# A change to a kernel

A Trainium2 kernel in Tile for eight cores. Each change is traced through the code before it is run; then its result is given, and at the end why.

## The reference

~~~python
import numpy as np
import jax
import jax.numpy as jnp
def _softmax(x, axis=-1):
    return jax.nn.softmax(x, axis=axis)
def _gelu(x):
    return jax.nn.gelu(x, approximate=True)
def _silu(x):
    return jax.nn.silu(x)
def _sigmoid(x):
    return jax.nn.sigmoid(x)
def _layernorm(x, axis=-1, eps=1e-05):
    m = jnp.mean(x, axis=axis, keepdims=True)
    v = jnp.var(x, axis=axis, keepdims=True)
    return (x - m) / jnp.sqrt(v + eps)
def _scatter_add(tgt, idx, src, axis=0):
    return tgt.at[idx].add(src)
def _segment_sum(src, seg, n):
    return jax.ops.segment_sum(src, seg, n)
kernel_name = 'mk_sandwich_d1_jaxref_r4_d23767'
def setup_float32(seed: int=0):
    np.random.seed(seed)
    _w = jnp.asarray
    def _L0_attn_setup():
        import jax, jax.numpy as jnp
        import numpy as np
        def log_g(x):
            return jnp.where(x >= 0, jnp.log(jax.nn.relu(x) + 0.5), -jax.nn.softplus(-x))
        key = jax.random.key(0)
        k1, k2, k3 = jax.random.split(key, 3)
        B, S, D = (4, 1024, 512)
        D_INNER = int(D * 1.5)
        x = jax.random.normal(k1, (B, S, D), dtype=jnp.float32)
        w_hg = jax.random.normal(k2, (D, 2 * D_INNER), dtype=jnp.float32) * D ** (-0.5)
        w_out = jax.random.normal(k3, (D_INNER, D), dtype=jnp.float32) * D_INNER ** (-0.5)
        return {'x': x, 'w_hg': w_hg, 'w_out': w_out}
    _L0_attn_in = _L0_attn_setup()
    def _L0_ffn_setup():
        import jax, jax.numpy as jnp
        import numpy as np
        NUM_EXPERTS = 8
        TOP_K = 2
        EMB = 512
        MLP = 1024
        B, S = (4, 256)
        key = jax.random.key(0)
        ks = jax.random.split(key, 5)
        scale_x = 1.0
        return {'x': jax.random.normal(ks[0], (B, S, EMB), dtype=jnp.float32), 'gate_kernel': jax.random.normal(ks[1], (EMB, NUM_EXPERTS), dtype=jnp.float32) / np.sqrt(EMB), 'w0_kernel': jax.random.normal(ks[2], (NUM_EXPERTS, EMB, MLP), dtype=jnp.float32) / np.sqrt(EMB), 'w1_kernel': jax.random.normal(ks[3], (NUM_EXPERTS, EMB, MLP), dtype=jnp.float32) / np.sqrt(EMB), 'wo_kernel': jax.random.normal(ks[4], (NUM_EXPERTS, MLP, EMB), dtype=jnp.float32) / np.sqrt(MLP)}
    _L0_ffn_in = _L0_ffn_setup()
    _d = {'L0_attn_x': _L0_attn_in['x'], 'L0_attn_w_hg': _L0_attn_in['w_hg'], 'L0_attn_w_out': _L0_attn_in['w_out'], 'L0_ffn_gate_kernel': _L0_ffn_in['gate_kernel'], 'L0_ffn_w0_kernel': _L0_ffn_in['w0_kernel'], 'L0_ffn_w1_kernel': _L0_ffn_in['w1_kernel'], 'L0_ffn_wo_kernel': _L0_ffn_in['wo_kernel']}
    _x0 = _d['L0_attn_x']
    _d['L0_attn_x'] = jax.random.normal(jax.random.fold_in(jax.random.key(0), 1), (2, 1024, 512), dtype=_x0.dtype)
    del _x0
    return _d
def reference_float32(L0_attn_x, L0_attn_w_hg, L0_attn_w_out, L0_ffn_gate_kernel, L0_ffn_w0_kernel, L0_ffn_w1_kernel, L0_ffn_wo_kernel):
    def _L0_attn_ref(x, w_hg, w_out):
        import jax, jax.numpy as jnp
        import numpy as np
        def log_g(x):
            return jnp.where(x >= 0, jnp.log(jax.nn.relu(x) + 0.5), -jax.nn.softplus(-x))
        hg = jnp.einsum('bsd,de->bse', x, w_hg)
        hidden, gate = jnp.split(hg, 2, axis=-1)
        log_coeffs = -jax.nn.softplus(gate)
        log_z = -jax.nn.softplus(-gate)
        log_values = log_z + log_g(hidden)
        a_star = jnp.cumsum(log_coeffs, axis=1)
        log_h = a_star + jax.lax.cumlogsumexp(log_values - a_star, axis=1)
        h = jnp.exp(log_h)
        out = jnp.einsum('bse,ed->bsd', h, w_out)
        return out
    def _L0_ffn_ref(x, gate_kernel, w0_kernel, w1_kernel, wo_kernel):
        import jax, jax.numpy as jnp
        import numpy as np
        NUM_EXPERTS = 8
        TOP_K = 2
        EMB = 512
        MLP = 1024
        B, S = (4, 256)
        gate_logits = jnp.einsum('bsd,de->bse', x, gate_kernel)
        top_k_weights, top_k_indices = jax.lax.top_k(gate_logits, TOP_K)
        top_k_weights = jax.nn.softmax(top_k_weights.astype(jnp.float32), axis=-1).astype(x.dtype)
        one_hot = jax.nn.one_hot(top_k_indices, NUM_EXPERTS, dtype=x.dtype)
        combine = jnp.einsum('bsk,bske->bse', top_k_weights, one_hot)
        h0 = jnp.einsum('bsd,edm->bsem', x, w0_kernel)
        h1 = jnp.einsum('bsd,edm->bsem', x, w1_kernel)
        inter = jax.nn.silu(h0) * h1
        out = jnp.einsum('bse,bsem,emd->bsd', combine, inter, wo_kernel)
        return out
    x = L0_attn_x
    x = x + _layernorm(_L0_attn_ref(_layernorm(x, axis=-1), L0_attn_w_hg, L0_attn_w_out), axis=-1)
    x = x + _layernorm(_L0_ffn_ref(_layernorm(x, axis=-1), L0_ffn_gate_kernel, L0_ffn_w0_kernel, L0_ffn_w1_kernel, L0_ffn_wo_kernel), axis=-1)
    return x
_drawn_inputs = setup_float32
def setup_float32(seed=0):
    import zlib
    import numpy as np
    out = dict(_drawn_inputs(seed))
    spreads = {}
    factors = {}
    for name, (base, spread) in spreads.items():
        noise = np.random.default_rng([zlib.crc32(name.encode()), seed]).standard_normal(out[name].shape)
        drawn = base * np.exp(spread * noise) if base else spread * noise
        out[name] = jnp.asarray(drawn.astype(out[name].dtype))
    for name, factor in factors.items():
        out[name] = (out[name] * factor).astype(out[name].dtype)
    return out
def setup_inputs():
    return {k: jnp.asarray(v).astype(jnp.bfloat16) for k, v in setup_float32(0).items()}
def reference(**inputs):
    out = reference_float32(**{k: v.astype(jnp.float32) for k, v in inputs.items()})
    return jax.tree.map(lambda v: v.astype(jnp.bfloat16), out)
~~~

## The kernel

This version passes the check below.

~~~python
import numpy as np
from concourse import dve_ops, mybir
import concourse.bass as bass
from concourse.libnrt import PhysicalAddress, get_dma_mask_from_physical, logical_to_physical_core_id
BF = mybir.dt.bfloat16
F16 = mybir.dt.float16
F32 = mybir.dt.float32
I32 = mybir.dt.int32
U32 = mybir.dt.uint32
ALU = mybir.AluOpType
ACT = mybir.ActivationFunctionType
ET = mybir.EngineType
RG = [list(range(8))]
EPS = 1e-5
DEPTH = 4
NE = 4
W = 512
BIG = 3.38e38
YW = 768
def input_shard_spec():
    return {
        "L0_attn_x": ("core_a", ("core_b", "hbm"), None),
        "L0_ffn_w0_kernel": ("hbm", None, None),
        "L0_ffn_w1_kernel": ("hbm", None, None),
        "L0_ffn_wo_kernel": ("hbm", None, None),
    }
def kernel(tc, ins, outs):
    nc = tc.nc
    pe = nc.tensor
    x_in = ins["L0_attn_x"]
    whg_in = ins["L0_attn_w_hg"]
    wout_in = ins["L0_attn_w_out"]
    g_in = ins["L0_ffn_gate_kernel"]
    w0_in, w1_in, wo_in = ins["L0_ffn_w0_kernel"], ins["L0_ffn_w1_kernel"], ins["L0_ffn_wo_kernel"]
    out = outs[0]
    ctab = np.zeros((8, 20), np.float32)
    for c in range(8):
        for s in range(8):
            m = 1.0 if (s // 4 == c // 4 and s % 4 < c % 4) else 0.0
            ctab[c, s] = m
            ctab[c, 8 + s] = 1.0 - m
        ctab[c, 16:20] = NE * (c % 2) + np.arange(NE)
    ctab_t = nc.inline_tensor(ctab, name="ctab")
    sb_cm = tc.sbuf_pool(name="sb", bufs=1)
    sb = sb_cm.__enter__()
    at_cm = tc.sbuf_pool(name="at", bufs=1)
    ps_cm = tc.psum_pool(name="ps", bufs=1)
    ps = ps_cm.__enter__()
    at = at_cm.__enter__()
    chain = []
    def load(dst, src):
        d = nc.sync.dma_start(out=dst, in_=src)
        if len(chain) >= DEPTH:
            tc.add_manual_dep(d.ins, chain[-DEPTH].ins.name, mybir.DependencyInfo(mybir.DependencyClass.Sync, mybir.DependencyReason.DATA), reason="pace")
        chain.append(d)
    x_sb = sb.tile([128, 2, 512], BF, name="x_sb")
    nc.sync.dma_start(out=x_sb[:, 0], in_=x_in[0, 0:128])
    nc.scalar.dma_start(out=x_sb[:, 1], in_=x_in[0, 128:256])
    whg = at.tile([128, 4, 1536], BF, name="whg")
    whg_v = whg_in.rearrange("(k p) e -> p k e", p=128)
    for lo in (0, 384):
        nc.sync.dma_start(out=whg[:, :, lo:lo + 384], in_=whg_v[:, :, lo:lo + 384])
        nc.sync.dma_start(out=whg[:, :, 768 + lo:1152 + lo], in_=whg_v[:, :, 768 + lo:1152 + lo])
    wout = at.tile([128, 6, 512], BF, name="wout")
    nc.sync.dma_start(out=wout[:], in_=wout_in.rearrange("(k p) d -> p k d", p=128))
    gk = sb.tile([128, 4, 8], BF, name="gk")
    nc.sync.dma_start(out=gk[:], in_=g_in.rearrange("(k p) e -> p k e", p=128))
    pid = nc.sync.partition_id()
    cm = sb.tile([128, 20], F32, name="cm")
    nc.sync.dma_start(out=cm[:], in_=ctab_t[bass.ds(pid, 1), :].to_broadcast([128, 20]))
    wts, walls = [], []
    for e in range(NE):
        wall = sb.tile([128, 24, 512], BF, name=f"wall_{e}")
        walls.append(wall)
        w0 = wall[:, 0:8].rearrange("p (k a) m -> p k (a m)", a=2)
        w1 = wall[:, 8:16].rearrange("p (k a) m -> p k (a m)", a=2)
        wo = wall[:, 16:24]
        for dst, srcw in ((w0, w0_in[e]), (w1, w1_in[e]), (wo, wo_in[e])):
            n = dst.shape[1]
            sv = srcw.rearrange("(k p) m -> p k m", p=128)
            for q in range(4):
                load(dst[:, q * n // 4:(q + 1) * n // 4], sv[:, q * n // 4:(q + 1) * n // 4])
        wts.append((w0, w1, wo))
    hb = [ps.tile([128, 512], F32, name=f"hb{i}") for i in range(4)]
    yb = [ps.tile([128, 512], F32, name=f"yb{i}") for i in range(2)]
    G = ps.tile([128, 512], F32, name="G")
    CP = ps.tile([128, 512], F32, name="CP")
    H0 = CP[:].bitcast(F16)[:, 0:512].rearrange("p (a b) -> p a b", a=4)
    H = [H0, yb[1][:].bitcast(F16)[:, 0:512].rearrange("p (a b) -> p a b", a=4)]
    zb = sb.tile([128, 512], BF, name="zb")
    nc.vector.memset(zb[:], 0.0)
    def warm(n, rhs):
        for _ in range(n):
            pe.matmul(hb[3][:, 0:rhs.shape[1]], zb[:, 0:128], rhs, start=True, stop=True, skip_group_check=True)
    for z in (G, CP):
        pe.matmul(z[:], zb[:, 0:128], zb[:], start=True, stop=True, skip_group_check=True)
    warm(7, zb[:])
    tiny = sb.tile([128, 1], F32, name="tiny")
    nc.vector.memset(tiny[:], 0.0)
    nc.scalar.activation(tiny[:], tiny[:], ACT.Sigmoid)
    nhalf = sb.tile([128, 1], F32, name="nhalf")
    nc.vector.memset(nhalf[:], -0.5)
    ebase = sb.tile([128, 4], F32, name="ebase")
    nc.vector.memset(ebase[:], float(np.e))
    mone = sb.tile([128, 4], F32, name="mone")
    nc.vector.memset(mone[:], -1.0)
    zeros = sb.tile([128, 256], F32, name="zeros")
    nc.vector.memset(zeros[:], 0.0)
    onesf = sb.tile([128, 9], F32, name="onesf")
    nc.vector.memset(onesf[:], 1.0)
    ones16 = sb.tile([128, 128], F16, name="ones16")
    nc.gpsimd.memset(ones16[:], 1.0)
    id16 = sb.tile([128, 128], F16, name="id16")
    nc.gpsimd.affine_select(out=id16[:], in_=ones16[:], pattern=[[-1, 128]], compare_op=ALU.is_equal, fill=0.0, base=0, channel_multiplier=1)
    ones = sb.tile([128, 128], BF, name="ones")
    nc.gpsimd.memset(ones[:], 1.0)
    tri = sb.tile([128, 128], BF, name="tri")
    nc.gpsimd.affine_select(out=tri[:], in_=ones[:], pattern=[[1, 128]], compare_op=ALU.is_gt, fill=0.0, base=0, channel_multiplier=-1)
    idb = sb.tile([128, 128], BF, name="idb")
    nc.gpsimd.affine_select(out=idb[:], in_=ones[:], pattern=[[-1, 128]], compare_op=ALU.is_equal, fill=0.0, base=0, channel_multiplier=1)
    def rstd(mv, nm):
        rs = sb.tile([128, 1], F32, name=f"rs_{nm}")
        ve = sb.tile([128, 1], F32, name=f"ve_{nm}")
        nc.vector.tensor_scalar(out=ve[:], in0=mv[:, 1:2], scalar1=EPS, scalar2=None, op0=ALU.add)
        nc.gpsimd.tensor_tensor(out=rs[:], in0=ve[:], in1=nhalf[:], op=ALU.pow)
        return rs
    def stats(srcap, nm):
        st = sb.tile([128, 6], F32, name=f"st_{nm}")
        mv = sb.tile([128, 2], F32, name=f"mv_{nm}")
        nc.vector.bn_stats(st[:], srcap)
        nc.vector.bn_aggr(mv[:], st[:])
        return mv, rstd(mv, nm)
    x1s = sb.tile([128, 2, 512], F32, name="x1s")
    x2n = sb.tile([128, 2, 512], F16, name="x2n")
    xpe = sb.tile([128, 2, 512], F16, name="xpe")
    ypo = sb.tile([128, 2, 512], BF, name="ypo")
    ype = sb.tile([128, 2, 512], BF, name="ype")
    xo = sb.tile([128, 2, 512], BF, name="xo")
    every = walls[0][:, 0:16].rearrange("p (r t) d -> p r t d", t=2)
    recv = sb.tile([48, 256], F16, name="recv")
    shift = sb.tile([128, 2], F32, name="shift")
    posm = sb.tile([128, 4, NE], F32, name="posm")
    w12 = sb.tile([128, 4, 2], F32, name="w12")
    slot = sb.tile([128, 4, 2], F32, name="slot")
    cnt_i = sb.tile([1, 16], I32, name="cnt_i")
    off_i = sb.tile([1, 16], I32, name="off_i")
    yp = [[sb.tile([128, 2, YW], BF, name=f"yp{h}{i}") for i in range(2)] for h in range(2)]
    mkz = sb.tile([128, 8, NE], BF, name="mkz")
    nc.vector.memset(mkz[:], 0.0)
    sA = sb.tile([128, 6, 9], F32, name="sA")
    sH = sb.tile([128, 6, 9], F32, name="sH")
    nc.vector.memset(sA[:], 0.0)
    nc.vector.memset(sH[:], 0.0)
    def to_pair(cc, dst, srcap, sem):
        for arm in tc.SwitchCoreId([ET.Pool], n=128):
            pa = PhysicalAddress.from_phys(arm.pa.phys ^ 1)
            cc.remote_dma(dst, srcap, remote_sem=sem, pid=pa.pnc, routing_id=pa.rid, dma_engine_mask=0xFFFF)
        cc.wait_inc(sem, 16, acquire=[dst])
    cc_cm = tc.collective(replica_groups=RG, shared_outs=[recv[:], xpe[:]], sems=3)
    cc = cc_cm.__enter__()
    xnT = at.tile([128, 4, 256], F16, name="xnT")
    for t in range(2):
        mv, rs = stats(x_sb[:, t], f"x{t}")
        xn = sb.tile([128, 512], F16, name=f"xn{t}")
        nc.vector.tensor_scalar(out=xn[:], in0=x_sb[:, t], scalar1=mv[:, 0:1], scalar2=rs[:], op0=ALU.subtract, op1=ALU.mult)
        for k in range(4):
            pe.transpose(H[t][:, k], xn[:, k * 128:(k + 1) * 128], id16[:])
        (nc.scalar.copy if t == 0 else nc.vector.tensor_copy)(xnT[:, :, t * 128:(t + 1) * 128], H[t])
    hl = at.tile([128, 6, 256], F16, name="hl")
    Ac = at.tile([128, 6, 256], F16, name="Ac")
    with tc.sbuf_pool(name="sc", bufs=3) as sc:
        A_, S_, V_ = {}, {}, {}
        def scanA(j):
            nc.vector.tensor_tensor_scan(out=Ac[:, j], data0=A_[j][:], data1=zeros[:], initial=1.0, op0=ALU.mult, op1=ALU.add)
        def scanH(j):
            nc.vector.tensor_tensor_scan(out=hl[:, j], data0=A_[j][:], data1=V_[j][:], initial=0.0, op0=ALU.mult, op1=ALU.add)
        def gv(j):
            hg, sg, g = S_[j]
            if j in VEC:
                nc.vector.scalar_tensor_tensor(out=g[:], in0=hg[:, 0], scalar=0.5, in1=sg[:, 0], op0=ALU.add, op1=ALU.max)
            v = sc.tile([128, 256], F32, name="v")
            nc.gpsimd.tensor_tensor(out=v[:], in0=g[:], in1=sg[:, 1], op=ALU.mult)
            V_[j] = v
        VEC = (0, 4, 5)
        order = {0: ["A0", "g0"], 1: ["A1", "h0"], 2: ["A2", "h1"], 3: ["A3", "h2"], 4: ["g4", "A4"], 5: ["g5", "h3", "A5", "h4", "h5"]}
        with tc.manual_schedule(engines={ET.DVE}):
            for j in range(6):
                hg = hb[j % 4][:].rearrange("p (s c) -> p s c", s=2)
                for s in range(2):
                    for k in range(4):
                        pe.matmul(hg[:, s], whg[:, k, s * 768 + j * 128:s * 768 + (j + 1) * 128], xnT[:, k], start=(k == 0), stop=(k == 3), skip_group_check=True)
                a = sc.tile([128, 256], F32, name="a", bufs=6)
                nc.scalar.activation(a[:], hg[:, 1], ACT.Sigmoid, scale=-1.0)
                A_[j] = a
                sg = sc.tile([128, 2, 256], F32, name="sg")
                g = sc.tile([128, 256], F32, name="g")
                S_[j] = (hg, sg, g)
                if j not in VEC:
                    rl = sc.tile([128, 256], F32, name="rl")
                    ng = sc.tile([128, 256], F32, name="ng")
                    nc.scalar.activation(ng[:], hg[:, 0], ACT.Relu, scale=-1.0)
                    nc.scalar.activation(rl[:], hg[:, 0], ACT.Relu)
                    nc.scalar.activation(sg[:, 1], hg[:, 1], ACT.Sigmoid)
                    nc.scalar.activation(sg[:, 0], ng[:], ACT.Sigmoid, scale=-1.0)
                    nc.gpsimd.tensor_tensor(out=g[:], in0=rl[:], in1=sg[:, 0], op=ALU.add)
                    gv(j)
                else:
                    last_a = nc.scalar.activation(sg[:], hg, ACT.Sigmoid)
                for op in order[j]:
                    {"A": scanA, "h": scanH, "g": gv}[op[0]](int(op[1]))
    pe.transpose(H0[0:6, 0], Ac[:, :, 255], id16[:])
    pe.transpose(H0[0:6, 1], hl[:, :, 255], id16[:])
    endsT = sb.tile([6, 256], F16, name="endsT")
    ecp = nc.vector.tensor_copy(endsT[:], H0[0:6, 0:2].rearrange("p a b -> p (a b)"))
    warm(12, hl[:, 5])
    inc = cc.remote_dma_broadcast_einops(recv[:], endsT[:], remote_sem=cc.sems[0], repeat="R p f -> S (R p) f")
    cc.wait_inc(cc.sems[0], inc, acquire=[recv[:]])
    def later(ins_):
        tc.add_manual_dep(ins_.ins, ecp.ins.name, mybir.DependencyInfo(mybir.DependencyClass.Sync, mybir.DependencyReason.DATA), reason="idle time")
    iota1 = sb.tile([128, 512], F16, name="iota1")
    later(nc.gpsimd.iota(iota1[:], pattern=[[1, 512]], base=1, channel_multiplier=0, allow_small_or_imprecise_dtypes=True))
    sp = nc.scalar.activation(tiny[:], tiny[:], ACT.Silu)
    tc.add_manual_dep(sp.ins, last_a.ins.name, mybir.DependencyInfo(mybir.DependencyClass.Sync, mybir.DependencyReason.DATA), reason="table")
    for q in range(4):
        yz = nc.scalar.copy(yp[q // 2][q % 2][:].rearrange("p d s -> p (d s)").rearrange("p (a b) -> p a b", b=512), zb[:].unsqueeze(1).to_broadcast([128, 3, 512]))
        tc.add_manual_dep(yz.ins, last_a.ins.name, mybir.DependencyInfo(mybir.DependencyClass.Sync, mybir.DependencyReason.DATA), reason="idle time")
    for t in range(2):
        for j in range(6):
            pe.matmul(yb[t][:], hl[:, j, t * 128:(t + 1) * 128], wout[:, j], start=(j == 0), stop=False, skip_group_check=True)
    for i in range(2):
        pe.transpose(H0[:, i, 0:48], recv[:, i * 128:(i + 1) * 128], id16[0:48, 0:48])
    for _ in range(6):
        pe.matmul(hb[3][:], recv[:, 0:128], zb[0:48, :], start=True, stop=True, skip_group_check=True)
    rv = [H0[:, i, 0:48].rearrange("p (r i) -> p i r", r=8) for i in range(2)]
    cm_m = cm[:, 0:8].unsqueeze(1).to_broadcast([128, 6, 8])
    cm_n = cm[:, 8:16].unsqueeze(1).to_broadcast([128, 6, 8])
    nc.vector.tensor_tensor(out=sA[:, :, 1:9], in0=rv[0], in1=cm_n, op=ALU.max)
    nc.vector.tensor_tensor(out=sH[:, :, 1:9], in0=rv[1], in1=cm_m, op=ALU.mult)
    hin = sb.tile([128, 6, 9], F32, name="hin")
    nc.vector.tensor_tensor_scan(out=hin[:].rearrange("p a b -> p (a b)"), data0=sA[:].rearrange("p a b -> p (a b)"), data1=sH[:].rearrange("p a b -> p (a b)"), initial=0.0, op0=ALU.mult, op1=ALU.add)
    Ah = at.tile([128, 6, 256], F16, name="Ah")
    for j in range(6):
        if True:
            nc.vector.tensor_scalar(out=Ah[:, j], in0=Ac[:, j], scalar1=hin[:, j, 8:9], scalar2=None, op0=ALU.mult)
    for t in range(2):
        for j in range(6):
            pe.matmul(yb[t][:], Ah[:, j, t * 128:(t + 1) * 128], wout[:, j], start=False, stop=(j == 5), skip_group_check=True)
    warm(14, Ah[:, 5])
    x2T = at.tile([128, 4, 4, 128], F16, name="x2T")
    lps = [hb[0][:, 0:8], hb[1][:, 0:8], hb[2][:, 0:8], G[:, 0:8]]
    def logits(t, srcap, eng):
        for k in range(4):
            pe.transpose(H[t % 2][:, k], srcap[:, k * 128:(k + 1) * 128], id16[:])
        eng(x2T[:, t], H[t % 2])
        for k in range(4):
            pe.matmul(lps[t], x2T[:, t, k], gk[:, k], start=(k == 0), stop=(k == 3), skip_group_check=True)
    def bn(t, srcap, nm):
        st = sb.tile([128, 6], F32, name=f"st_{nm}{t}")
        nc.vector.bn_stats(st[:], srcap)
        return st
    def ag(t, st, nm):
        mv = sb.tile([128, 2], F32, name=f"mv_{nm}{t}")
        nc.vector.bn_aggr(mv[:], st[:])
        return mv, rstd(mv, f"{nm}{t}")
    def resid(t, rs):
        nc.vector.scalar_tensor_tensor(out=x1s[:, t], in0=yb[t][:], scalar=rs[:], in1=x_sb[:, t], op0=ALU.mult, op1=ALU.add)
    def norm(t, mv2, rs2):
        nc.vector.tensor_scalar(out=x2n[:, t], in0=x1s[:, t], scalar1=mv2[:, 0:1], scalar2=rs2[:], op0=ALU.subtract, op1=ALU.mult)
    with tc.manual_schedule(engines={ET.DVE, ET.Pool}):
        h0 = ag(0, bn(0, yb[0][:], "o"), "o")
        h1 = ag(1, bn(1, yb[1][:], "o"), "o")
        resid(0, h0[1])
        y0 = bn(0, x1s[:, 0], "y")
        resid(1, h1[1])
        y0 = ag(0, y0, "y")
        y1 = ag(1, bn(1, x1s[:, 1], "y"), "y")
        norm(0, *y0)
        norm(1, *y1)
    to_pair(cc, xpe[:, 0], x2n[:, 0], cc.sems[1])
    to_pair(cc, xpe[:, 1], x2n[:, 1], cc.sems[2])
    for t, hh in ((0, h0), (1, h1)):
        nc.gpsimd.tensor_tensor(out=shift[:, t:t + 1], in0=hh[0][:, 0:1], in1=hh[1][:], op=ALU.mult)
    for t in range(2):
        logits(t, x2n[:, t], nc.scalar.copy)
    logits(2, xpe[:, 0], nc.scalar.copy)
    warm(8, x2n[:, 1, 0:256])
    logits(3, xpe[:, 1], nc.vector.tensor_copy)
    for _ in range(1):
        pe.matmul(hb[3][:], x2T[:, 3, 3], zb[:], start=True, stop=True, skip_group_check=True)
    mx = sb.tile([128, 4, 8], F32, name="mx")
    ix = sb.tile([128, 4, 8], U32, name="ix")
    with tc.manual_schedule(engines={ET.DVE}):
        for t in range(3):
            nc.vector.max(mx[:, t], lps[t])
        for t in range(3):
            nc.vector.max_index(ix[:, t], mx[:, t], lps[t])
        nc.vector.max(mx[:, 3], lps[3])
        nc.vector.max_index(ix[:, 3], mx[:, 3], lps[3])
    dd = sb.tile([128, 4], F32, name="dd")
    nc.gpsimd.tensor_tensor(out=dd[:], in0=mx[:, :, 1], in1=mx[:, :, 0], op=ALU.subtract)
    nc.gpsimd.tensor_tensor(out=dd[:], in0=ebase[:], in1=dd[:], op=ALU.pow)
    den = sb.tile([128, 4], F32, name="den")
    nc.gpsimd.tensor_scalar(out=den[:], in0=dd[:], scalar1=1.0, scalar2=None, op0=ALU.add)
    nc.gpsimd.tensor_tensor(out=w12[:, :, 0], in0=den[:], in1=mone[:], op=ALU.pow)
    nc.gpsimd.tensor_tensor(out=w12[:, :, 1], in0=dd[:], in1=w12[:, :, 0], op=ALU.mult)
    mjj = sb.tile([128, 4, 2, NE], BF, name="mjj")
    nc.vector.tensor_tensor(out=mjj[:], in0=cm[:, 16:20].unsqueeze(1).unsqueeze(1).to_broadcast([128, 4, 2, NE]), in1=ix[:, :, 0:2].unsqueeze(3).to_broadcast([128, 4, 2, NE]), op=ALU.is_equal)
    mk = mkz[:, 4:8]
    nc.vector.tensor_tensor(out=mk, in0=mjj[:, :, 0], in1=mjj[:, :, 1], op=ALU.add)
    rp = G[:, 32:56].rearrange("p (t e) -> p t e", t=6)
    for s_ in range(1, 5):
        pe.matmul(rp[:, 0:5], ones[:], mkz[:, 4 - s_:9 - s_], start=(s_ == 1), stop=False, skip_group_check=True)
    pe.matmul(rp[:, 0:4], tri[:], mk, start=False, stop=True, skip_group_check=True)
    for i in range(2):
        pe.matmul(rp[:, 5], ones[:], mk[:, i], start=(i == 0), stop=(i == 1), skip_group_check=True)
    for _ in range(1):
        pe.matmul(hb[3][0:32, :], mkz[:].rearrange("p a b -> p (a b)"), zb[:], start=True, stop=True, skip_group_check=True)
    nc.vector.scalar_tensor_tensor(out=posm[:], in0=rp[:, 0:4], scalar=1.0, in1=mk, op0=ALU.add, op1=ALU.mult)
    nc.vector.tensor_scalar(out=cnt_i[:, 0:4], in0=rp[0:1, 4], scalar1=1.0, scalar2=None, op0=ALU.max)
    rsb = sb.tile([128, 6, NE], F32, name="rsb")
    nc.vector.tensor_copy(rsb[:], rp)
    xt = [x2n[:, 0], x2n[:, 1], xpe[:, 0], xpe[:, 1]]
    cc_cm.__exit__(None, None, None)
    at_cm.__exit__(None, None, None)
    ff_cm = tc.sbuf_pool(name="ff", bufs=2)
    ff = ff_cm.__enter__()
    srs = {}
    def shapes(eng, first, cols, n, top, nm):
        regs = [eng.alloc_register(f"{nm}{i}") for i in range(n)]
        eng.load(regs, cnt_i[0:1, cols:cols + n])
        rs_ = [eng.shape_register(first + i) for i in range(n)]
        cs = [eng.snap(r, donate=True, min_val=1, max_val=top) for r in regs]
        for i in range(0, n, 4):
            eng.move_shape(rs_[i:i + 4], [[(1, c), (1, 1), (1, 1), (1, 1)] for c in cs[i:i + 4]])
        for i, sr in enumerate(rs_):
            srs[eng, first + i] = sr
    def dyn(eng, i, ap):
        return ap.shape_from_register(srs[eng, i])
    shapes(pe, 0, 0, 1, W, "cntp")
    shapes(nc.scalar, 0, 0, 4, W, "cnta")
    gb = [yb[0], yb[1], G, CP]
    lb = hb + [G, CP]
    lbn = [0]
    def onehot(e, t, P):
        o, i = P[t][:], iota1[:]
        if e > 0:
            o, i = dyn(nc.vector, e, o), dyn(nc.vector, e, i)
        nc.vector.tensor_scalar(out=o, in0=i, scalar1=posm[:, t, e:e + 1], scalar2=None, op0=ALU.is_equal)
    def onehots():
        return [ff.tile([128, W], BF, name=f"P{t}") for t in range(4)]
    def gather(e, P, d, xg):
        z = gb[d if e == 0 else d % 2]
        for t in range(4):
            pe.matmul(dyn(pe, e, z[:]), xt[t][:, d * 128:(d + 1) * 128], dyn(pe, e, P[t][:]), start=(t == 0), stop=(t == 3), skip_group_check=True)
        def evac():
            if d % 2 == 0:
                nc.scalar.activation(dyn(nc.scalar, e, xg[:, d]), dyn(nc.scalar, e, z[:]), ACT.Copy)
            else:
                nc.vector.tensor_copy(dyn(nc.vector, e, xg[:, d]), dyn(nc.vector, e, z[:]))
        return evac
    muls = []
    pend = []
    def flush():
        for f in pend:
            f()
        pend.clear()
    def L1(e, xg, fill):
        w0, w1, _ = wts[e]
        hT = ff.tile([128, 8, W], BF, name="hT")
        for m in range(8):
            h = [lb[lbn[0] % 6], lb[(lbn[0] + 1) % 6]]
            lbn[0] += 2
            for s, wt in ((0, w0), (1, w1)):
                for k in range(4):
                    pe.matmul(dyn(pe, e, h[s][:]), wt[:, k, m * 128:(m + 1) * 128], dyn(pe, e, xg[:, k]), start=(k == 0), stop=(k == 3), skip_group_check=True)
            sl_ = ff.tile([128, W], BF, name="sl", bufs=3)
            nc.scalar.activation(dyn(nc.scalar, e, sl_[:]), dyn(nc.scalar, e, h[0][:]), ACT.Silu)
            mul = nc.vector.custom_op(dve_ops.TENSOR_MUL_SAT, out=dyn(nc.vector, e, hT[:, m]), in0=dyn(nc.vector, e, sl_[:]), in1=dyn(nc.vector, e, h[1][:]), s0=BIG, s1=-BIG)
            muls.append(mul)
            flush()
            for f in fill.get(m, ()):
                r_ = f()
                if r_ is not None:
                    pend.append(r_)
        return hT
    def L2(e, hT, d):
        wo = wts[e][2]
        z = yb[d % 2] if e < 3 or d < 2 else (G, CP)[d - 2]
        for k in range(8):
            pe.matmul(dyn(pe, e, z[:]), wo[:, k, d * 128:(d + 1) * 128], dyn(pe, e, hT[:, k]), start=(k == 0), stop=(k == 7), skip_group_check=True)
        def evac():
            cp, off = (nc.scalar.copy, offa) if d % 2 == 0 else (nc.vector.tensor_copy, offv)
            cp(yp[1][d % 2][:, d // 2, bass.ds(off[4 + e], 256)], z[:, bass.ds(off[8 + e], 256)])
            cp(yp[0][d % 2][:, d // 2, bass.ds(off[e], 256)], z[:, 0:256])
        return evac
    P0 = onehots()
    for t in range(4):
        onehot(0, t, P0)
    shapes(nc.vector, 0, 0, 4, W, "cntv")
    xgs = [ff.tile([128, 4, W], BF, name="xg", bufs=4) for _ in range(4)]
    for d in range(4):
        gather(0, P0, d, xgs[0])()
    cx = sb.tile([128, 2, 5], F32, name="cx")
    c0 = sb.tile([128, 2, 5], F32, name="c0")
    nc.vector.memset(c0[:], 1.0)
    nc.vector.memset(c0[:, :, 0:1], 0.0)
    nc.vector.memset(cx[:], 0.0)
    nc.vector.tensor_copy(cx[:, 0, 1:5], rsb[:, 5])
    nc.vector.tensor_tensor(out=cx[:, 1, 1:5], in0=rsb[:, 4], in1=rsb[:, 5], op=ALU.subtract)
    incl = sb.tile([128, 2, 5], F32, name="incl")
    nc.vector.tensor_tensor_scan(out=incl[:].rearrange("p a b -> p (a b)"), data0=c0[:].rearrange("p a b -> p (a b)"), data1=cx[:].rearrange("p a b -> p (a b)"), initial=0.0, op0=ALU.mult, op1=ALU.add)
    nc.vector.tensor_copy(off_i[:, 0:8].rearrange("p (a b) -> p a b", a=2), incl[0:1, :, 0:4])
    nc.vector.tensor_copy(off_i[:, 8:12], rsb[0:1, 5])
    fl = sb.tile([1, 2], F32, name="fl")
    nc.vector.tensor_tensor(out=fl[:, 0:1], in0=incl[0:1, 0, 4:5], in1=incl[0:1, 1, 4:5], op=ALU.max)
    nc.vector.tensor_scalar(out=fl[:, 1:2], in0=fl[:, 0:1], scalar1=384.0, scalar2=511.0, op0=ALU.is_gt, op1=ALU.mult)
    nc.vector.tensor_scalar(out=cnt_i[:, 4:5], in0=fl[:, 1:2], scalar1=1.0, scalar2=None, op0=ALU.add)
    nc.vector.tensor_scalar(out=cnt_i[:, 5:6], in0=fl[:, 1:2], scalar1=127.0 / 511.0, scalar2=1.0, op0=ALU.mult, op1=ALU.add)
    gs = sb.tile([128, 4, NE], F32, name="gs")
    nc.vector.scalar_tensor_tensor(out=gs[:, 0:2], in0=rsb[:, 0:2], scalar=1.0, in1=incl[:, 0, 0:4].unsqueeze(1).to_broadcast([128, 2, NE]), op0=ALU.add, op1=ALU.add)
    bB = sb.tile([128, NE], F32, name="bB")
    nc.vector.tensor_tensor(out=bB[:], in0=incl[:, 1, 0:4], in1=rsb[:, 5], op=ALU.subtract)
    nc.vector.scalar_tensor_tensor(out=gs[:, 2:4], in0=rsb[:, 2:4], scalar=1.0, in1=bB[:].unsqueeze(1).to_broadcast([128, 2, NE]), op0=ALU.add, op1=ALU.add)
    gm = sb.tile([128, 4, 2, NE], F32, name="gm")
    nc.vector.tensor_tensor(out=gm[:], in0=gs[:].unsqueeze(2).to_broadcast([128, 4, 2, NE]), in1=mjj[:], op=ALU.mult)
    nc.vector.reduce_sum(slot[:].unsqueeze(3), gm[:], axis=mybir.AxisListType.X)
    def offsets(eng, cols, n, top, nm):
        rg = [eng.alloc_register(f"{nm}{e}") for e in range(n)]
        eng.load(rg, off_i[0:1, cols:cols + n])
        return [eng.snap(r, donate=True, min_val=0, max_val=top[i // 4]) for i, r in enumerate(rg)]
    offa = offsets(nc.scalar, 0, 12, (512, 512, 256), "offa")
    offv = offsets(nc.vector, 0, 12, (512, 512, 256), "offv")
    C = ff.tile([128, 4, 4, 128], F16, name="C", bufs=1)
    pas = {}
    def cmat(t):
        pa = ff.tile([128, 512], F16, name="pa", bufs=4)
        pb = ff.tile([128, 512], F16, name="pb", bufs=4)
        for j, q in enumerate((pa, pb)):
            nc.vector.tensor_scalar(out=q[:], in0=iota1[:], scalar1=slot[:, t, j:j + 1], scalar2=w12[:, t, j:j + 1], op0=ALU.is_equal, op1=ALU.mult)
        nc.gpsimd.tensor_tensor(out=pa[:], in0=pa[:], in1=pb[:], op=ALU.add)
        pas[t] = pa
    def ctrans(t):
        z = yb[t % 2]
        for q in range(4):
            pe.matmul(z[:, q * 128:(q + 1) * 128], pas[t][:, q * 128:(q + 1) * 128], idb[:], start=True, stop=True, skip_group_check=True)
        return lambda: (nc.scalar.copy if t % 2 == 0 else nc.vector.tensor_copy)(C[:, t].rearrange("p a b -> p (a b)"), z[:])
    hts = []
    shapes(pe, 1, 1, 5, W, "cntq")
    shapes(nc.vector, 4, 4, 1, W, "widv")
    Ps = [P0, onehots(), None, None]
    for t in range(4):
        onehot(1, t, Ps[1])
    ysl = walls[1][:, 0:8].rearrange("p (h s) d -> p h s d", h=2)
    acc = [z[:] for z in hb]
    def ytrans(h, sl, z):
        for d in range(4):
            o, i = z[:, d * 128:(d + 1) * 128], idb[:]
            if sl == 3:
                o, i = dyn(pe, 5, o), dyn(pe, 5, i)
            pe.matmul(o, yp[h][d % 2][:, d // 2, sl * 128:(sl + 1) * 128], i, start=True, stop=True, skip_group_check=True)
        if sl == 3:
            nc.vector.tensor_copy(dyn(nc.vector, 4, ysl[:, h, sl]), dyn(nc.vector, 4, z[:]))
        else:
            (nc.scalar.copy if sl % 2 == 0 else nc.vector.tensor_copy)(ysl[:, h, sl], z[:])
    def combine(t):
        for sl in range(4):
            o, r = acc[t], ysl[:, t // 2, sl]
            if sl == 3:
                o, r = dyn(pe, 4, o), dyn(pe, 4, r)
            pe.matmul(o, C[:, t, sl], r, start=(sl == 0), stop=False, skip_group_check=True)
    def idadd(t):
        pe.matmul(acc[t], idb[:], ype[:, t], start=False, stop=True, skip_group_check=True)
    with tc.manual_schedule(engines={ET.PE, ET.DVE, ET.Activation}):
        for e in range(4):
            fill = {m: [] for m in range(8)}
            if e < 3:
                for d in range(4):
                    fill[d + (3 if e == 0 else 0)].append(lambda e=e, d=d: gather(e + 1, Ps[e + 1], d, xgs[e + 1]))
            if e > 0:
                for d in range(4):
                    fill[d + (0 if e == 3 else 4)].append(lambda e=e, d=d: L2(e - 1, hts[e - 1], d))
            if e < 2:
                Ps[e + 2] = onehots()
                for t in range(4):
                    fill[4 + t].append(lambda e=e, t=t: onehot(e + 2, t, Ps[e + 2]))
            if e == 2:
                c2_cm = tc.collective(replica_groups=RG, shared_outs=[ype[:], walls[0][:]], sems=10)
                c2 = c2_cm.__enter__()
                for t in range(4):
                    fill[2 * t].append(lambda t=t: cmat((t + 2) % 4))
            if e == 3:
                for t in range(4):
                    fill[4 + t].append(lambda t=t: ctrans((t + 2) % 4))
            hts.append(L1(e, xgs[e], fill))
        flush()
        for d in range(4):
            L2(3, hts[3], d)()
        for sl in range(4):
            ytrans(1, sl, (hb[0], hb[1], yb[0], yb[1])[sl])
        combine(2)
        nc.scalar.copy(ypo[:, 0], acc[2])
        for sl in range(4):
            ytrans(0, sl, (G, CP, yb[0], yb[1])[sl])
        combine(0)
        combine(3)
        nc.scalar.copy(ypo[:, 1], acc[3])
    to_pair(c2, ype[:, 0], ypo[:, 0], c2.sems[0])
    to_pair(c2, ype[:, 1], ypo[:, 1], c2.sems[1])
    with tc.manual_schedule(engines={ET.PE}):
        idadd(0)
        combine(1)
        idadd(1)
    ov = out.rearrange("b (q t p) d -> p (b q) t d", t=2, p=128)
    with tc.manual_schedule(engines={ET.DVE}):
        fs_, nbs, x2s = [], [], []
        def fnb(t):
            nb = sb.tile([128, 1], F32, name=f"nb{t}")
            nc.vector.scalar_tensor_tensor(out=nb[:], in0=fs_[t][0][:, 0:1], scalar=fs_[t][1][:], in1=shift[:, t:t + 1], op0=ALU.mult, op1=ALU.add)
            nbs.append(nb)
        def fx2(t):
            x2 = ff.tile([128, 512], F32, name="x2")
            nc.vector.scalar_tensor_tensor(out=x2[:], in0=acc[t], scalar=fs_[t][1][:], in1=x1s[:, t], op0=ALU.mult, op1=ALU.add)
            x2s.append(x2)
        def fxo(t):
            nc.vector.tensor_scalar(out=xo[:, t], in0=x2s[t][:], scalar1=nbs[t][:], scalar2=None, op0=ALU.subtract)
        for t in range(2):
            fs_.append(ag(t, bn(t, acc[t], "f"), "f"))
            fnb(t)
            fx2(t)
            fxo(t)
    for t in range(2):
        for arm in tc.SwitchCoreId([ET.Pool, ET.SP, ET.Activation], n=512):
            lgc = arm.logical
            r = lgc % 8
            par = arm.pa.node_id & 1
            phys = [logical_to_physical_core_id(lgc - r + q, par, trn_type="TRN2") for q in range(8)]
            bits = [bin(get_dma_mask_from_physical(phys[q], phys[0])).count("1") for q in range(1, 8)]
            if r:
                pa_ = PhysicalAddress.from_phys(phys[0], node_id=arm.pa.node_id)
                c2.remote_dma(every[:, r, t], xo[:, t], remote_sem=c2.sems[2 + 4 * t + r // 2], pid=pa_.pnc, routing_id=pa_.rid, dma_engine_mask=get_dma_mask_from_physical(arm.pa.phys, phys[0]))
            else:
                nc.sync.dma_start(out=ov[:, 0, t], in_=xo[:, t])
                for q in range(4):
                    lo = max(2 * q, 1)
                    c2.wait_inc(c2.sems[2 + 4 * t + q], sum(bits[lo - 1:2 * q + 1]), acquire=[every[:, lo:2 * q + 2, t]])
                    (nc.sync if q < 2 else nc.scalar).dma_start(out=ov[:, lo:2 * q + 2, t], in_=every[:, lo:2 * q + 2, t])
    c2_cm.__exit__(None, None, None)
    ff_cm.__exit__(None, None, None)
    ps_cm.__exit__(None, None, None)
    sb_cm.__exit__(None, None, None)
~~~

## The check

Each version is built for the chip and then run in the instruction-level simulator with its race detector on. The run must end, and the outputs must be finite and agree with the reference within bounds. A version can fail by a data race, a semaphore race, a deadlock, NaN or inf, wrong values, a read of memory that it has not written, or a refusal by the build. The simulator fills memory that was never written with NaN and refuses most reads of bytes that still belong to an earlier tile. Tile gives a tile its slot at its first write; tiles of one tag take their slots in the order in which the code first writes them, while other ready work may be reordered; a deadlock over slots is found when the kernel is built. The race detector takes semaphore waits and drains, with what follows from them, as order. Queue order serves between TensorE's matmuls and transposes, except in the row-tile case below; on another engine it does not order a compute instruction's write after an earlier compute instruction's read, whatever the distance. It also counts as data races, when nothing orders them, two engines on one PSUM bank and 32-partition quadrant, reads included; two matmuls from different row tiles of one tiling mode into one bank and quadrant; and two Pool instructions in which different Q7 cores both read or both write the same 16 partitions, the cores being counted from each operand's start partition. A wait on an engine's compute instruction covers its earlier compute instructions. Most reads of SBUF or PSUM bytes last written under another tensor's name are refused, padding included.

## Change 1, to the kernel above

~~~diff
--- before.py
+++ after.py
@@ -138,6 +138,8 @@
     xo = sb.tile([128, 2, 512], BF, name="xo")
     every = walls[0][:, 0:16].rearrange("p (r t) d -> p r t d", t=2)
     recv = sb.tile([48, 256], F16, name="recv")
+    lgm = sb.tile([128, 2, 8], F32, name="lgm")
+    lgo = sb.tile([128, 2, 8], F32, name="lgo")
     shift = sb.tile([128, 2], F32, name="shift")
     posm = sb.tile([128, 4, NE], F32, name="posm")
     w12 = sb.tile([128, 4, 2], F32, name="w12")
@@ -156,7 +158,7 @@
             pa = PhysicalAddress.from_phys(arm.pa.phys ^ 1)
             cc.remote_dma(dst, srcap, remote_sem=sem, pid=pa.pnc, routing_id=pa.rid, dma_engine_mask=0xFFFF)
         cc.wait_inc(sem, 16, acquire=[dst])
-    cc_cm = tc.collective(replica_groups=RG, shared_outs=[recv[:], xpe[:]], sems=3)
+    cc_cm = tc.collective(replica_groups=RG, shared_outs=[recv[:], xpe[:], lgo[:]], sems=4)
     cc = cc_cm.__enter__()
     xnT = at.tile([128, 4, 256], F16, name="xnT")
     for t in range(2):
@@ -246,14 +248,17 @@
         for j in range(6):
             pe.matmul(yb[t][:], Ah[:, j, t * 128:(t + 1) * 128], wout[:, j], start=False, stop=(j == 5), skip_group_check=True)
     warm(14, Ah[:, 5])
-    x2T = at.tile([128, 4, 4, 128], F16, name="x2T")
-    lps = [hb[0][:, 0:8], hb[1][:, 0:8], hb[2][:, 0:8], G[:, 0:8]]
-    def logits(t, srcap, eng):
+    x2T = at.tile([128, 2, 4, 128], F16, name="x2T")
+    TB = [z[:].bitcast(F16)[:, 0:256].rearrange("p (a b) -> p a b", a=2) for z in (CP, G, hb[0], hb[1])]
+    def logits(t):
+        lp = (hb[2], yb[0])[t][:, 0:8]
+        for h in range(2):
+            for k in range(2):
+                pe.transpose(TB[2 * t + h][:, k], x2n[:, t, (2 * h + k) * 128:(2 * h + k + 1) * 128], id16[:])
+            (nc.scalar.copy if h == 0 else nc.vector.tensor_copy)(x2T[:, t, 2 * h:2 * h + 2], TB[2 * t + h])
         for k in range(4):
-            pe.transpose(H[t % 2][:, k], srcap[:, k * 128:(k + 1) * 128], id16[:])
-        eng(x2T[:, t], H[t % 2])
-        for k in range(4):
-            pe.matmul(lps[t], x2T[:, t, k], gk[:, k], start=(k == 0), stop=(k == 3), skip_group_check=True)
+            pe.matmul(lp, x2T[:, t, k], gk[:, k], start=(k == 0), stop=(k == 3), skip_group_check=True)
+        nc.scalar.copy(lgm[:, t], lp)
     def bn(t, srcap, nm):
         st = sb.tile([128, 6], F32, name=f"st_{nm}{t}")
         nc.vector.bn_stats(st[:], srcap)
@@ -281,21 +286,15 @@
     for t, hh in ((0, h0), (1, h1)):
         nc.gpsimd.tensor_tensor(out=shift[:, t:t + 1], in0=hh[0][:, 0:1], in1=hh[1][:], op=ALU.mult)
     for t in range(2):
-        logits(t, x2n[:, t], nc.scalar.copy)
-    logits(2, xpe[:, 0], nc.scalar.copy)
-    warm(8, x2n[:, 1, 0:256])
-    logits(3, xpe[:, 1], nc.vector.tensor_copy)
-    for _ in range(1):
-        pe.matmul(hb[3][:], x2T[:, 3, 3], zb[:], start=True, stop=True, skip_group_check=True)
+        logits(t)
+    to_pair(cc, lgo[:], lgm[:], cc.sems[3])
+    warm(6, x2n[:, 1, 0:256])
     mx = sb.tile([128, 4, 8], F32, name="mx")
     ix = sb.tile([128, 4, 8], U32, name="ix")
-    with tc.manual_schedule(engines={ET.DVE}):
-        for t in range(3):
-            nc.vector.max(mx[:, t], lps[t])
-        for t in range(3):
-            nc.vector.max_index(ix[:, t], mx[:, t], lps[t])
-        nc.vector.max(mx[:, 3], lps[3])
-        nc.vector.max_index(ix[:, 3], mx[:, 3], lps[3])
+    for t in range(4):
+        lg = (lgm if t < 2 else lgo)[:, t % 2]
+        nc.vector.max(mx[:, t], lg)
+        nc.vector.max_index(ix[:, t], mx[:, t], lg)
     dd = sb.tile([128, 4], F32, name="dd")
     nc.gpsimd.tensor_tensor(out=dd[:], in0=mx[:, :, 1], in1=mx[:, :, 0], op=ALU.subtract)
     nc.gpsimd.tensor_tensor(out=dd[:], in0=ebase[:], in1=dd[:], op=ALU.pow)
@@ -338,8 +337,9 @@
         return ap.shape_from_register(srs[eng, i])
     shapes(pe, 0, 0, 1, W, "cntp")
     shapes(nc.scalar, 0, 0, 4, W, "cnta")
-    gb = [yb[0], yb[1], G, CP]
-    lb = hb + [G, CP]
+    aux = [yb[0], yb[1], G, CP]
+    axn = [0]
+    lb = hb
     lbn = [0]
     def onehot(e, t, P):
         o, i = P[t][:], iota1[:]
@@ -348,8 +348,11 @@
         nc.vector.tensor_scalar(out=o, in0=i, scalar1=posm[:, t, e:e + 1], scalar2=None, op0=ALU.is_equal)
     def onehots():
         return [ff.tile([128, W], BF, name=f"P{t}") for t in range(4)]
+    def bank():
+        axn[0] += 1
+        return aux[axn[0] % 4]
     def gather(e, P, d, xg):
-        z = gb[d if e == 0 else d % 2]
+        z = bank()
         for t in range(4):
             pe.matmul(dyn(pe, e, z[:]), xt[t][:, d * 128:(d + 1) * 128], dyn(pe, e, P[t][:]), start=(t == 0), stop=(t == 3), skip_group_check=True)
         def evac():
@@ -368,7 +371,7 @@
         w0, w1, _ = wts[e]
         hT = ff.tile([128, 8, W], BF, name="hT")
         for m in range(8):
-            h = [lb[lbn[0] % 6], lb[(lbn[0] + 1) % 6]]
+            h = [lb[lbn[0] % 4], lb[(lbn[0] + 1) % 4]]
             lbn[0] += 2
             for s, wt in ((0, w0), (1, w1)):
                 for k in range(4):
@@ -385,51 +388,63 @@
         return hT
     def L2(e, hT, d):
         wo = wts[e][2]
-        z = yb[d % 2] if e < 3 or d < 2 else (G, CP)[d - 2]
+        z = bank()
         for k in range(8):
             pe.matmul(dyn(pe, e, z[:]), wo[:, k, d * 128:(d + 1) * 128], dyn(pe, e, hT[:, k]), start=(k == 0), stop=(k == 7), skip_group_check=True)
-        def evac():
+        def evac(regions=(1, 0)):
             cp, off = (nc.scalar.copy, offa) if d % 2 == 0 else (nc.vector.tensor_copy, offv)
-            cp(yp[1][d % 2][:, d // 2, bass.ds(off[4 + e], 256)], z[:, bass.ds(off[8 + e], 256)])
-            cp(yp[0][d % 2][:, d // 2, bass.ds(off[e], 256)], z[:, 0:256])
+            if 1 in regions:
+                cp(yp[1][d % 2][:, d // 2, bass.ds(off[4 + e], 256)], z[:, bass.ds(off[8 + e], 256)])
+            if 0 in regions:
+                cp(yp[0][d % 2][:, d // 2, bass.ds(off[e], 256)], z[:, 0:256])
         return evac
     P0 = onehots()
     for t in range(4):
         onehot(0, t, P0)
     shapes(nc.vector, 0, 0, 4, W, "cntv")
     xgs = [ff.tile([128, 4, W], BF, name="xg", bufs=4) for _ in range(4)]
+    g0 = [bank() for _ in range(4)]
+    for t in range(4):
+        for d in range(4):
+            pe.matmul(dyn(pe, 0, g0[d][:]), xt[t][:, d * 128:(d + 1) * 128], dyn(pe, 0, P0[t][:]), start=(t == 0), stop=(t == 3), skip_group_check=True)
     for d in range(4):
-        gather(0, P0, d, xgs[0])()
-    cx = sb.tile([128, 2, 5], F32, name="cx")
-    c0 = sb.tile([128, 2, 5], F32, name="c0")
-    nc.vector.memset(c0[:], 1.0)
-    nc.vector.memset(c0[:, :, 0:1], 0.0)
-    nc.vector.memset(cx[:], 0.0)
-    nc.vector.tensor_copy(cx[:, 0, 1:5], rsb[:, 5])
-    nc.vector.tensor_tensor(out=cx[:, 1, 1:5], in0=rsb[:, 4], in1=rsb[:, 5], op=ALU.subtract)
+        nc.scalar.activation(dyn(nc.scalar, 0, xgs[0][:, d]), dyn(nc.scalar, 0, g0[d][:]), ACT.Copy)
     incl = sb.tile([128, 2, 5], F32, name="incl")
-    nc.vector.tensor_tensor_scan(out=incl[:].rearrange("p a b -> p (a b)"), data0=c0[:].rearrange("p a b -> p (a b)"), data1=cx[:].rearrange("p a b -> p (a b)"), initial=0.0, op0=ALU.mult, op1=ALU.add)
-    nc.vector.tensor_copy(off_i[:, 0:8].rearrange("p (a b) -> p a b", a=2), incl[0:1, :, 0:4])
-    nc.vector.tensor_copy(off_i[:, 8:12], rsb[0:1, 5])
-    fl = sb.tile([1, 2], F32, name="fl")
-    nc.vector.tensor_tensor(out=fl[:, 0:1], in0=incl[0:1, 0, 4:5], in1=incl[0:1, 1, 4:5], op=ALU.max)
-    nc.vector.tensor_scalar(out=fl[:, 1:2], in0=fl[:, 0:1], scalar1=384.0, scalar2=511.0, op0=ALU.is_gt, op1=ALU.mult)
-    nc.vector.tensor_scalar(out=cnt_i[:, 4:5], in0=fl[:, 1:2], scalar1=1.0, scalar2=None, op0=ALU.add)
-    nc.vector.tensor_scalar(out=cnt_i[:, 5:6], in0=fl[:, 1:2], scalar1=127.0 / 511.0, scalar2=1.0, op0=ALU.mult, op1=ALU.add)
-    gs = sb.tile([128, 4, NE], F32, name="gs")
-    nc.vector.scalar_tensor_tensor(out=gs[:, 0:2], in0=rsb[:, 0:2], scalar=1.0, in1=incl[:, 0, 0:4].unsqueeze(1).to_broadcast([128, 2, NE]), op0=ALU.add, op1=ALU.add)
-    bB = sb.tile([128, NE], F32, name="bB")
-    nc.vector.tensor_tensor(out=bB[:], in0=incl[:, 1, 0:4], in1=rsb[:, 5], op=ALU.subtract)
-    nc.vector.scalar_tensor_tensor(out=gs[:, 2:4], in0=rsb[:, 2:4], scalar=1.0, in1=bB[:].unsqueeze(1).to_broadcast([128, 2, NE]), op0=ALU.add, op1=ALU.add)
-    gm = sb.tile([128, 4, 2, NE], F32, name="gm")
-    nc.vector.tensor_tensor(out=gm[:], in0=gs[:].unsqueeze(2).to_broadcast([128, 4, 2, NE]), in1=mjj[:], op=ALU.mult)
-    nc.vector.reduce_sum(slot[:].unsqueeze(3), gm[:], axis=mybir.AxisListType.X)
+    def prep_offsets():
+        cx = sb.tile([128, 2, 5], F32, name="cx")
+        c0 = sb.tile([128, 2, 5], F32, name="c0")
+        nc.vector.memset(c0[:], 1.0)
+        nc.vector.memset(c0[:, :, 0:1], 0.0)
+        nc.vector.memset(cx[:], 0.0)
+        nc.vector.tensor_copy(cx[:, 0, 1:5], rsb[:, 5])
+        nc.vector.tensor_tensor(out=cx[:, 1, 1:5], in0=rsb[:, 4], in1=rsb[:, 5], op=ALU.subtract)
+        nc.vector.tensor_tensor_scan(out=incl[:].rearrange("p a b -> p (a b)"), data0=c0[:].rearrange("p a b -> p (a b)"), data1=cx[:].rearrange("p a b -> p (a b)"), initial=0.0, op0=ALU.mult, op1=ALU.add)
+        nc.vector.tensor_copy(off_i[:, 0:8].rearrange("p (a b) -> p a b", a=2), incl[0:1, :, 0:4])
+        nc.vector.tensor_copy(off_i[:, 8:12], rsb[0:1, 5])
+        fl = sb.tile([1, 2], F32, name="fl")
+        nc.vector.tensor_tensor(out=fl[:, 0:1], in0=incl[0:1, 0, 4:5], in1=incl[0:1, 1, 4:5], op=ALU.max)
+        nc.vector.tensor_scalar(out=fl[:, 1:2], in0=fl[:, 0:1], scalar1=384.0, scalar2=511.0, op0=ALU.is_gt, op1=ALU.mult)
+        nc.vector.tensor_scalar(out=cnt_i[:, 4:5], in0=fl[:, 1:2], scalar1=1.0, scalar2=None, op0=ALU.add)
+        nc.vector.tensor_scalar(out=cnt_i[:, 5:6], in0=fl[:, 1:2], scalar1=127.0 / 511.0, scalar2=1.0, op0=ALU.mult, op1=ALU.add)
+    def prep_slots():
+        gs = sb.tile([128, 4, NE], F32, name="gs")
+        nc.vector.scalar_tensor_tensor(out=gs[:, 0:2], in0=rsb[:, 0:2], scalar=1.0, in1=incl[:, 0, 0:4].unsqueeze(1).to_broadcast([128, 2, NE]), op0=ALU.add, op1=ALU.add)
+        bB = sb.tile([128, NE], F32, name="bB")
+        nc.vector.tensor_tensor(out=bB[:], in0=incl[:, 1, 0:4], in1=rsb[:, 5], op=ALU.subtract)
+        nc.vector.scalar_tensor_tensor(out=gs[:, 2:4], in0=rsb[:, 2:4], scalar=1.0, in1=bB[:].unsqueeze(1).to_broadcast([128, 2, NE]), op0=ALU.add, op1=ALU.add)
+        gm = sb.tile([128, 4, 2, NE], F32, name="gm")
+        nc.vector.tensor_tensor(out=gm[:], in0=gs[:].unsqueeze(2).to_broadcast([128, 4, 2, NE]), in1=mjj[:], op=ALU.mult)
+        nc.vector.reduce_sum(slot[:].unsqueeze(3), gm[:], axis=mybir.AxisListType.X)
     def offsets(eng, cols, n, top, nm):
         rg = [eng.alloc_register(f"{nm}{e}") for e in range(n)]
         eng.load(rg, off_i[0:1, cols:cols + n])
         return [eng.snap(r, donate=True, min_val=0, max_val=top[i // 4]) for i, r in enumerate(rg)]
-    offa = offsets(nc.scalar, 0, 12, (512, 512, 256), "offa")
-    offv = offsets(nc.vector, 0, 12, (512, 512, 256), "offv")
+    offa, offv = [], []
+    def prep_regs():
+        offa.extend(offsets(nc.scalar, 0, 12, (512, 512, 256), "offa"))
+        offv.extend(offsets(nc.vector, 0, 12, (512, 512, 256), "offv"))
+        shapes(pe, 1, 1, 5, W, "cntq")
+        shapes(nc.vector, 4, 4, 1, W, "widv")
     C = ff.tile([128, 4, 4, 128], F16, name="C", bufs=1)
     pas = {}
     def cmat(t):
@@ -440,16 +455,12 @@
         nc.gpsimd.tensor_tensor(out=pa[:], in0=pa[:], in1=pb[:], op=ALU.add)
         pas[t] = pa
     def ctrans(t):
-        z = yb[t % 2]
+        z = bank()
         for q in range(4):
             pe.matmul(z[:, q * 128:(q + 1) * 128], pas[t][:, q * 128:(q + 1) * 128], idb[:], start=True, stop=True, skip_group_check=True)
         return lambda: (nc.scalar.copy if t % 2 == 0 else nc.vector.tensor_copy)(C[:, t].rearrange("p a b -> p (a b)"), z[:])
     hts = []
-    shapes(pe, 1, 1, 5, W, "cntq")
-    shapes(nc.vector, 4, 4, 1, W, "widv")
     Ps = [P0, onehots(), None, None]
-    for t in range(4):
-        onehot(1, t, Ps[1])
     ysl = walls[1][:, 0:8].rearrange("p (h s) d -> p h s d", h=2)
     acc = [z[:] for z in hb]
     def ytrans(h, sl, z):
@@ -479,6 +490,12 @@
             if e > 0:
                 for d in range(4):
                     fill[d + (0 if e == 3 else 4)].append(lambda e=e, d=d: L2(e - 1, hts[e - 1], d))
+            if e == 0:
+                fill[0].append(prep_offsets)
+                for t in range(4):
+                    fill[1].append(lambda t=t: onehot(1, t, Ps[1]))
+                fill[2].append(prep_regs)
+                fill[7].append(prep_slots)
             if e < 2:
                 Ps[e + 2] = onehots()
                 for t in range(4):
@@ -493,17 +510,20 @@
                     fill[4 + t].append(lambda t=t: ctrans((t + 2) % 4))
             hts.append(L1(e, xgs[e], fill))
         flush()
-        for d in range(4):
-            L2(3, hts[3], d)()
+        ev = [L2(3, hts[3], d) for d in range(4)]
+        for f in ev:
+            f((1,))
         for sl in range(4):
-            ytrans(1, sl, (hb[0], hb[1], yb[0], yb[1])[sl])
+            ytrans(1, sl, (hb[0], hb[1], hb[3], hb[0])[sl])
+        for f in ev:
+            f((0,))
         combine(2)
         nc.scalar.copy(ypo[:, 0], acc[2])
+        combine(3)
+        nc.vector.tensor_copy(ypo[:, 1], acc[3])
         for sl in range(4):
-            ytrans(0, sl, (G, CP, yb[0], yb[1])[sl])
+            ytrans(0, sl, bank())
         combine(0)
-        combine(3)
-        nc.scalar.copy(ypo[:, 1], acc[3])
     to_pair(c2, ype[:, 0], ypo[:, 0], c2.sems[0])
     to_pair(c2, ype[:, 1], ypo[:, 1], c2.sems[1])
     with tc.manual_schedule(engines={ET.PE}):
~~~

### Trace

1. The diff, hunk by hunk.
- Tiles `lgm` and `lgo`, [128, 2, 8] F32, 64 bytes per partition each, in pool `sb`.
- The first collective gains shared output `lgo[:]` and goes from 3 to 4 sems.
- `x2T` shrinks to two t. `TB` views F16 quarters of CP, G, hb[0] and hb[1]; `logits(t)` runs for own tokens only, into hb[2] and yb[0], then copies to `lgm`.
- `to_pair(cc, lgo[:], lgm[:], cc.sems[3])`; max and max_index read SBUF, outside a manual schedule.
- `aux`/`axn`/`bank()` rotate yb[0], yb[1], G, CP; `lb` becomes the four hb banks.
- `evac` takes regions; the gather of expert 0 is written out with t outermost and evacuated on ScalarE.
- Offsets, slots, registers and the one-hots of expert 1 move into `fill` of e == 0.
- The tail splits the evacuations, moves ytrans banks, and runs combine(3) before ytrans(0).

2. Logits banks. For t=0, h=0 writes CP and h=1 writes G, each as two blocks of 128 F16 columns, hence 128 fp32 words. For t=1 they are hb[0] and hb[1]. Each transpose output is unit-stride with an even length starting on a 4-byte boundary, which the Trainium skill's PSUM page requires for elements to land at their own address. CP was last read through `rv` by the sA and sH operations; hb[0] and hb[1] by the sigmoids and `gv`; yb[0] by bn and resid. All are named views of the same tiles, so the accesses carry dependencies. The copies go to `x2T[:, t, 2h:2h+2]`, shape [128, 2, 128] on both sides, covering k = 0..3 before the four matmuls. Each lp group lies alone in its bank with start at k=0. Later `rp` in G, columns 32:56, begins with start=True after the `TB[1]` copy. Closed.

3. The exchange. Who writes `lgo` before `nc.vector.max(mx[:, t], lg)`? The partner's remote DMA, with `cc.wait_inc(sem, 16, acquire=[dst])` behind it. sems[3] is the fourth of `sems=4`, is used once, and the mask 0xFFFF gives 16 increments, matched by 16. `lgm` receives both halves through `nc.scalar.copy(lgm[:, t], lp)` before the send reads it. Can the cores block each other? Every core sends xpe 0, xpe 1, then lgo, each send ahead of its own wait, and the lgo send depends only on local logits. No cycle arises.

4. Meaning of `lgo`. Half t−2 of the partner is its logits for its x2n[:, t−2], which is what xpe[:, t−2] holds. The old code computed those logits from xpe with the same gk. mx and ix thus keep the token order `xt = [x2n 0, x2n 1, xpe 0, xpe 1]`. xpe itself is now first read by the gathers, after its acquire waits. Values agree.

5. Gather of expert 0. `axn` goes 1, 2, 3, 4: g0 = yb[1], G, CP, yb[0], distinct banks, so four interleaved groups each keep their own start at t=0. The outputs use `dyn(pe, 0, ...)`, loaded by `shapes(pe, 0, 0, 1, ...)`; the ACTs use `dyn(nc.scalar, 0)`, loaded before. G's `rp` is read by `rsb`, posm and cnt_i before the overwrite, in traced order. Fine.

6. Bank rotation against deferred evacuation. Could `bank()` hand out a bank whose evac sits unissued in `pend`? `flush()` runs before each m's fills, so pend holds only one m's entries. Trips: e=0 has one gather each at m=3..6 (yb[1], G, CP, yb[0]); e=1 has gathers at m=0..3 and L2 at m=4..7, one each; e=2 the same; e=3 has L2 at m=0..3 and ctrans at m=4..7. One per m, and reuse comes four m later, with the evac already issued. After `flush()`, L2(3) takes four distinct banks. No bank is handed out early.

7. L1 on hb only: m=0 takes hb[0], hb[1]; m=1 hb[2], hb[3]; m=2 hb[0], hb[1] after silu(0) and mul(0), both issued earlier. Nothing in `fill` touches hb. Order runs one way only, so no waiting cycle.

8. Deferred setup: are names ready when used? DVE at m=0: mul, then prep_offsets (writes incl, off_i 0:12, cnt_i 4:6). m=1: four onehot(1, t), using vector register 1, loaded before. m=2: prep_regs, whose loads on ACT, DVE and PE wait for the m=0 writes; PE registers 1..5 read cnt_i 1:6. m=3: first `gather(1)`, using `dyn(pe, 1)`, traced after prep_regs, so `srs` has the key. The one-hots came at m=1. `offa` and `offv` are lists extended in place, first indexed by L2(0)'s evac in e=1. prep_slots at e=0, m=7 writes `slot`; cmat reads it at e=2. All these setup fillers return None, so `pend` stays callable. Does ACT's load at m=2 stall in a circle? It follows silu(0..2); prep_offsets needs only mul(0) and rsb. No.

9. Pool tags. P0..P3 have two slots: the P0 set is first, Ps[1] written at m=1, Ps[2] at m=4..7 after all expert 0 gathers, Ps[3] in e=1 after the gather of expert 1 in e=0. xg has four slots, hT two, as many as live at once. The sb growth is 128 bytes while x2T loses 2 KiB in `at`.

10. Tail. `f((1,))` writes yp[1] for d=0..3; ytrans(1, ...) reads only yp[1]. It uses hb[0], hb[1], hb[3], hb[0]; sl=3 on hb[0] follows sl=0's scalar copy. Then `f((0,))` reads z[:, 0:256] of the four aux banks: did anything overwrite them? No `bank()` call lies between. yp[0] of expert 3 is still written after that of expert 2, so the tails are overwritten in the right order. combine(2) into hb[2] and combine(3) into hb[3] need h=1 (t//2 = 1) and C[:, 2], C[:, 3], all present. combine(3) starts after hb[3]'s ytrans copy. `nc.vector.tensor_copy(ypo[:, 1], acc[3])` is PSUM to SBUF, legal. ytrans(0) takes four banks after region 0 is issued; combine(0) overwrites hb[0] with start at sl=0, and idadd(0) adds to it with nothing between.

11. Stale columns. evac reads 256 columns though only the count is written. Can G now hold NaN? It was zeroed whole at the start, then got F16 transposes. A pair read as fp32 takes its exponent from the upper F16; the fp32 exponent is all ones only if the F16 exponent is, and normalised x2n stays far from that. Such columns are finite, under the same tile, and meet zeros in C. With sl=3 switched off, one column is written and one read. Closed.

12. Two engines on one bank: the hb pair is split, ACT on h[0] and DVE on h[1], with separate banks; lgm copies and TB copies read separate banks. Across fills each bank has one evacuating engine, and its next matmul waits on that.

13. Weighing. No fault was found. The riskiest new access is the late region 0 read of the four L2(3) banks, closed by `ytrans(1, sl, (hb[0], hb[1], hb[3], hb[0])[sl])`, which leaves aux alone; next is `lgo`, closed by the acquire on sems[3]. The forecast is a pass; what remains open is how the builder places register loads inside the manual schedule, which the printed lines do not show.

Verdict before the run: it passes the check (chance of passing: 85 in 100).

### Result

The version passed the check.

## Why change 1 passed

A near version gave wrong values:

~~~text
AssertionError: relative error 6.227087e-02 > 2e-2
assert 0.0622708688117345 < 0.02
~~~

From that version to this one:

~~~diff
--- before.py
+++ after.py
@@ -515,5 +515,5 @@
             f((1,))
         for sl in range(4):
-            ytrans(1, sl, (hb[0], hb[1], bank(), bank())[sl])
+            ytrans(1, sl, (hb[0], hb[1], hb[3], hb[0])[sl])
         for f in ev:
             f((0,))
~~~

The easiest place to break is the split evacuation. `ev = [L2(3, hts[3], d) for d in range(4)]` leaves four results in the `aux` banks. `f((1,))` empties only region 1, so `z[:, 0:256]` must survive until `f((0,))`. In between runs `ytrans(1, ...)`, and `(hb[0], hb[1], hb[3], hb[0])[sl]` keeps it off those banks.

The near version used `bank()` for sl 2 and 3. The count: 4 for `g0`, 4 in e=0, then 8 in each of e=1, 2 and 3 make 32. L2(3) takes calls 33 to 36: yb[1], G, CP, yb[0]. The tuple is built anew in each of the four iterations, so both `bank()` calls run every time, calls 37 to 44 in all. sl=2 picks call 41, yb[1], still holding d=0; sl=3 picks call 44, yb[0], still holding d=3. The full-width sl=2 transposes overwrite yb[1]; sl=3 overwrites yb[0] to the width in register 5 in each 128-column block. The region 0 copies then read transposed region 1 data into `yp[0]`, so expert 3's part for the core's own tokens is wrong.

Every access names the same tile and is traced in that order, so dependencies order them: no race, finite values, and an error of 6.2e-2 against 2e-2. The rule is from the code: `bank()` rotates without knowing whether a bank has been fully read.

On a chip. No chip run of this version is shown, and a pass in the simulator leaves that open.

The trace in hindsight. The forecast was right. Step 10 decided it: it asked whether anything overwrote the four banks before `f((0,))`, and step 13 ranked that read riskiest.

A false count stands in step 6: "reuse comes four m later". That holds within e=1, 2 and 3, but from the e=0 gathers at m=3..6 to those of e=1 at m=0..3 it is five. The conclusion stands, since a longer gap is safer. Step 9's "as many as live at once" fits hT but not xg, of which at most two tiles are live at once; four slots are more than enough. Step 11's "one column is written" is also short: with sl=3 off, `ytrans` writes one column in each of the four d blocks and the copy reads only the first, so its conclusion stands too.

Step 13's doubt about register loads inside the manual schedule is settled for the build and simulator by the pass. No step rested on left-out lines.

To carry over. When a bank's evacuation is split and part of it is delayed, count the rotating allocator's calls up to the last read, and check that everything issued between the parts uses other banks.
